# Output-stage semaphores out_add and out_stored counted from a base of one, with their initial increments and waits on every engine

A Trainium2 kernel in raw Bass, reviewed for correctness before it was run.

## The reference

~~~python
import numpy as np
import jax
import jax.numpy as jnp
def _softmax(x, axis=-1):
    return jax.nn.softmax(x, axis=axis)
def _gelu(x):
    return jax.nn.gelu(x, approximate=True)
def _silu(x):
    return jax.nn.silu(x)
def _sigmoid(x):
    return jax.nn.sigmoid(x)
def _layernorm(x, axis=-1, eps=1e-05):
    m = jnp.mean(x, axis=axis, keepdims=True)
    v = jnp.var(x, axis=axis, keepdims=True)
    return (x - m) / jnp.sqrt(v + eps)
def _scatter_add(tgt, idx, src, axis=0):
    return tgt.at[idx].add(src)
def _segment_sum(src, seg, n):
    return jax.ops.segment_sum(src, seg, n)
kernel_name = 'mk_adj_ffn_d1_adj_r2_c25afa'
def setup_inputs(seed: int=0):
    np.random.seed(seed)
    _w = jnp.asarray
    def _rec_inputs():
        import jax
        import jax.numpy as jnp
        _gk = jax.random.key(seed)
        x = 7.22e-05 + 1 * jax.random.normal(jax.random.fold_in(_gk, 1), (16, 512, 128), jnp.float32)
        _a = jax.random.bernoulli(jax.random.fold_in(_gk, 2), 0.00390625, (512, 512))
        _a = jnp.logical_or(_a, jnp.swapaxes(_a, -1, -2))
        _a = jnp.logical_or(_a, jnp.eye(512, dtype=bool))
        _af = _a.astype(jnp.float32)
        _af = _af * jax.random.uniform(jax.random.fold_in(_gk, 3), (512, 512), jnp.float32, 0.05, 0.000976562)
        adj = _af
        return (x, adj)
    x, adj = _rec_inputs()
    def _L0_gnn_setup():
        import jax, jax.numpy as jnp
        import numpy as np
        N_STEPS = 8
        SPATIAL_SCALE = 1.0
        key = jax.random.key(seed)
        ks = jax.random.split(key, 6)
        B, N, D = (32, 512, 128)
        x = jax.random.normal(ks[0], (B, N, D), dtype=jnp.float32)
        adj_mx = jax.random.uniform(ks[1], (N, N), dtype=jnp.float32) / N
        alpha_train = jnp.ones((N,), dtype=jnp.float32)
        w = jnp.eye(D, dtype=jnp.float32) + 0.01 * jax.random.normal(ks[2], (D, D), dtype=jnp.float32)
        d = jax.random.uniform(ks[3], (D,), dtype=jnp.float32)
        fc_in_w = jax.random.normal(ks[4], (D, D), dtype=jnp.float32) * (1.0 / np.sqrt(D))
        fc_in_b = jnp.zeros((D,), dtype=jnp.float32)
        return {'x': x, 'adj_mx': adj_mx, 'alpha_train': alpha_train, 'w': w, 'd': d, 'fc_in_w': fc_in_w, 'fc_in_b': fc_in_b, 'vt': 0}
    _L0_gnn_all = _L0_gnn_setup()
    _L0_gnn_in = {k: v for k, v in _L0_gnn_all.items() if k in ('alpha_train', 'w', 'd', 'fc_in_w', 'fc_in_b')}
    del _L0_gnn_all
    def _L0_ffn_setup():
        import jax, jax.numpy as jnp
        import numpy as np
        NUM_EXPERTS = 8
        TOP_K = 2
        B, S, D = (8, 4096, 128)
        def _moe(tokens, router_w, w1, b1, w2, b2):
            N = tokens.shape[0]
            E = router_w.shape[0]
            logits = tokens.astype(jnp.float32) @ router_w.astype(jnp.float32).T
            probs = jax.nn.softmax(logits, axis=-1)
            rw, re = jax.lax.top_k(probs, TOP_K)
            if TOP_K > 1:
                rw = rw / jnp.maximum(rw.sum(-1, keepdims=True), 1e-12)
            rw = rw.astype(tokens.dtype)
            combine = jnp.zeros((N, E), tokens.dtype).at[jnp.arange(N)[:, None], re].set(rw)
            out = tokens
            for e in range(E):
                h = jax.nn.gelu(tokens @ w1[e] + b1[e], approximate=False)
                y = h @ w2[e] + b2[e]
                out = out + combine[:, e:e + 1] * y
            return out
        key = jax.random.key(seed)
        ks = jax.random.split(key, 4)
        scale = 1.0 / np.sqrt(D).astype(np.float32)
        return {'input_embeddings': jax.random.normal(ks[0], (B, S, D), jnp.float32), 'router_w': jax.random.normal(ks[1], (NUM_EXPERTS, D), jnp.float32) * scale, 'w1': jax.random.normal(ks[2], (NUM_EXPERTS, D, D), jnp.float32) * scale, 'b1': jnp.zeros((NUM_EXPERTS, D), jnp.float32), 'w2': jax.random.normal(ks[3], (NUM_EXPERTS, D, D), jnp.float32) * scale, 'b2': jnp.zeros((NUM_EXPERTS, D), jnp.float32)}
    _L0_ffn_all = _L0_ffn_setup()
    _L0_ffn_in = {k: v for k, v in _L0_ffn_all.items() if k in ('router_w', 'w1', 'b1', 'w2', 'b2')}
    del _L0_ffn_all
    return {'x': x, 'adj': adj, 'L0_gnn_alpha_train': _L0_gnn_in['alpha_train'], 'L0_gnn_w': _L0_gnn_in['w'], 'L0_gnn_d': _L0_gnn_in['d'], 'L0_gnn_fc_in_w': _L0_gnn_in['fc_in_w'], 'L0_gnn_fc_in_b': _L0_gnn_in['fc_in_b'], 'L0_ffn_router_w': _L0_ffn_in['router_w'], 'L0_ffn_w1': _L0_ffn_in['w1'], 'L0_ffn_b1': _L0_ffn_in['b1'], 'L0_ffn_w2': _L0_ffn_in['w2'], 'L0_ffn_b2': _L0_ffn_in['b2']}
def reference(x, adj, L0_gnn_alpha_train, L0_gnn_w, L0_gnn_d, L0_gnn_fc_in_w, L0_gnn_fc_in_b, L0_ffn_router_w, L0_ffn_w1, L0_ffn_b1, L0_ffn_w2, L0_ffn_b2):
    import jax
    import jax.numpy as jnp
    def _L0_gnn_ref(x, adj_mx, alpha_train, w, d, fc_in_w, fc_in_b, vt):
        import jax, jax.numpy as jnp
        import numpy as np
        N_STEPS = 8
        SPATIAL_SCALE = 1.0
        x0 = jax.lax.stop_gradient(x)
        h = jnp.einsum('bnd,ed->bne', x, fc_in_w) + fc_in_b
        alph = jax.nn.sigmoid(alpha_train)[:, None]
        d_clamped = jnp.clip(d, 0.0, 1.0)
        w_eff = w * d_clamped @ w.T
        dt = jnp.float32(SPATIAL_SCALE / N_STEPS)
        def euler_step(h, _):
            ax = jnp.einsum('nm,bmd->bnd', adj_mx, h)
            f = alph * 0.5 * (ax - h) + h @ w_eff - h + x0
            return (h + dt * f, None)
        h, _ = jax.lax.scan(euler_step, h, None, length=N_STEPS)
        return h
    def _L0_ffn_ref(input_embeddings, router_w, w1, b1, w2, b2):
        import jax, jax.numpy as jnp
        import numpy as np
        NUM_EXPERTS = 8
        TOP_K = 2
        B, S, D = (8, 4096, 128)
        def _moe(tokens, router_w, w1, b1, w2, b2):
            N = tokens.shape[0]
            E = router_w.shape[0]
            logits = tokens.astype(jnp.float32) @ router_w.astype(jnp.float32).T
            probs = jax.nn.softmax(logits, axis=-1)
            rw, re = jax.lax.top_k(probs, TOP_K)
            if TOP_K > 1:
                rw = rw / jnp.maximum(rw.sum(-1, keepdims=True), 1e-12)
            rw = rw.astype(tokens.dtype)
            combine = jnp.zeros((N, E), tokens.dtype).at[jnp.arange(N)[:, None], re].set(rw)
            out = tokens
            for e in range(E):
                h = jax.nn.gelu(tokens @ w1[e] + b1[e], approximate=False)
                y = h @ w2[e] + b2[e]
                out = out + combine[:, e:e + 1] * y
            return out
        b, s, d = input_embeddings.shape
        tokens = input_embeddings.reshape(b * s, d)
        return _moe(tokens, router_w, w1, b1, w2, b2).reshape(b, s, d)
    x = x + _L0_gnn_ref(_layernorm(x, axis=-1), adj, L0_gnn_alpha_train, L0_gnn_w, L0_gnn_d, L0_gnn_fc_in_w, L0_gnn_fc_in_b, 0)
    x = x + _L0_ffn_ref(_layernorm(x, axis=-1), L0_ffn_router_w, L0_ffn_w1, L0_ffn_b1, L0_ffn_w2, L0_ffn_b2)
    return x
_drawn_inputs = setup_inputs
def setup_inputs(seed=0):
    import zlib
    import numpy as np
    out = dict(_drawn_inputs(seed))
    spreads = {'L0_gnn_alpha_train': (1.0, 0.6),
     'L0_gnn_fc_in_b': (0.0, 0.1),
     'L0_ffn_b1': (0.0, 0.446),
     'L0_ffn_b2': (0.0, 0.307)}
    factors = {'adj': 3.03}
    for name, (base, spread) in spreads.items():
        noise = np.random.default_rng([zlib.crc32(name.encode()), seed]).standard_normal(out[name].shape)
        drawn = base * np.exp(spread * noise) if base else spread * noise
        out[name] = jnp.asarray(drawn.astype(out[name].dtype))
    for name, factor in factors.items():
        out[name] = (out[name] * factor).astype(out[name].dtype)
    return out
~~~

## The kernel before

This version passed the check below.

Parts that the change does not touch are left out, as marked.

~~~python
import concourse.bass as bass
from concourse import mybir
from contextlib import ExitStack
from math import comb as binomial
FP32 = mybir.dt.float32
F32R = mybir.dt.float32r
I32 = mybir.dt.int32
ALU = mybir.AluOpType
ACT = mybir.ActivationFunctionType
AX = mybir.AxisListType
P = 128
STEPS = 8
DT = 1.0 / STEPS
EPS = 1e-5
BABY = 3
LAG = 3
RING = 4
def build(nc, x, adj, alpha, w, d, fc_w, fc_b, router_w, w1, b1, w2, b2, out):
    B, N, D = x.shape
    E = router_w.shape[0]
    NT = N // P
    GB = 2
    GROUPS = B // GB
    T = NT * GB
    ITEMS = GB * E
    W = GB * D
    C = 2 * E
    K = STEPS + 1
    assert D == P and K == BABY * BABY and N == 512
    ctx = ExitStack()
    with ctx:
        def sb(name, shape, dt=FP32):
            return ctx.enter_context(nc.sbuf_tensor(name, shape, dt))
        def sem(name):
            return ctx.enter_context(nc.semaphore(name))
# ... lines 36 to 45 left out
        LT = sb("LT", [P, BABY, 2, NT, N], F32R)
        M = sb("M", [P, 2, BABY, BABY, D], F32R)
# ... lines 48 to 61 left out
        GT = sb("GT", [P, GB, BABY, 2, N], F32R)
        y2s = GT[:, 0, :, :, :].rearrange("p i s n -> p (i s n)")[:, 0:2 * T * D] \
            .rearrange("p (s t b c) -> p s t b c", s=2, t=NT, b=GB)
        y1s = GT[:, 1, :, :, :].rearrange("p i s n -> p (i s n)")[:, 0:2 * T * D] \
            .rearrange("p (s t b c) -> p s t b c", s=2, t=NT, b=GB)
        Q = sb("Q", [P, BABY, NT, GB, D])
        y1 = Q[:, 2]
        w12_raw = Q[:, 0:2].rearrange("p k t b c -> p k (t b) c")
        scr = sb("scr", [P, 3, K, D])
        RP = scr[:, 0]
        SK = scr[:, 1]
        crep = scr[:, 2]
        x1 = scr[:, 0, 0:T, :].rearrange("p (t b) c -> p t b c", b=GB)
        z = scr[:, 1, 0:T, :].rearrange("p (t b) c -> p t b c", b=GB)
        res = scr[:, 2, 0:T, :].rearrange("p (t b) c -> p t b c", b=GB)
        bn = sb("bn", [P, 2, T, 6])
        mv = sb("mv", [P, 2, 3, T])
        ve = sb("ve", [P, 2, T])
        rstd = sb("rstd", [P, 2, T])
        zT = sb("zT", [P, 2, GB, N], F32R)
        rt = sb("rt", [P, 6, T, E])
        rm = sb("rm", [P, 10, T])
        cc = sb("cc", [P, T, C])
        combT = sb("combT", [C, GB, N], F32R)
        work = sb("work", [P, 5, N])
        hid = work[:, 0:2]
        scaled = work[:, 2:5]
        Lnat = work[:, 0:4]
        scs = sb("scs", [P, RING, 2, N], F32R)
        Lns = scs[:, :, :, :].rearrange("p r s n -> p s r n")
        yT = sb("yT", [P, N])
        outs = sb("outs", [P, GB, NT, D])
        bank = [ctx.enter_context(nc.psum_tensor(f"bank{i}", [P, 512], FP32)) for i in range(8)]
        rows_in, w_in, adj_in, w12_in, b2_in = (sem(n) for n in ("rows_in", "w_in", "adj_in", "w12_in", "b2_in"))
        pool_const, pool_own = sem("pool_const"), sem("pool_own")
        rows_t, w_t, cols_ready, sig_exp = sem("rows_t"), sem("w_t"), sem("cols_ready"), sem("sig_exp")
        set_own = sem("set_own")
        lnat_ready, lnat_hi, lnat_lo = sem("lnat_ready"), sem("lnat_hi"), sem("lnat_lo")
        wt_ready, weff_mm = sem("wt_ready"), sem("weff_mm")
        pow_mm, pow_ready = sem("pow_mm"), sem("pow_ready")
        lt_mm, lt_hi, lt_lo = sem("lt_mm"), sem("lt_hi"), sem("lt_lo")
        fr_mm, crep_mm, crep_ready = sem("fr_mm"), sem("crep_mm"), sem("crep_ready")
        m_sum, m_hi, m_lo = sem("m_sum"), sem("m_hi"), sem("m_lo")
        v1_ready, v2_mm, v2_read = sem("v1_ready"), sem("v2_mm"), sem("v2_read")
        wsp_hi, wsp_lo = sem("wsp_hi"), sem("wsp_lo")
        small_ready = sem("small_ready")
        x_in = sem("x_in")
        ln_own = [sem("ln1_own"), sem("ln2_own")]
        ln_ve = [sem("ln1_ve"), sem("ln2_ve")]
        ln_rstd = [sem("ln1_rstd"), sem("ln2_rstd")]
        x0_ready, x0_hi, x0_lo = sem("x0_ready"), sem("x0_hi"), sem("x0_lo")
        x0t_mm, x0t_hi, x0t_lo = sem("x0t_mm"), sem("x0t_hi"), sem("x0t_lo")
        gt_mm, gt_hi, gt_lo = sem("gt_mm"), sem("gt_hi"), sem("gt_lo")
        q_mm, q_ready = sem("q_mm"), sem("q_ready")
        y2_hi, y2_lo = sem("y2_hi"), sem("y2_lo")
        y1_mm, y1_add = sem("y1_mm"), sem("y1_add")
        y1_hi, y1_lo = sem("y1_hi"), sem("y1_lo")
        xq_ready = sem("xq_ready")
        h8_mm, x1_add = sem("h8_mm"), sem("x1_add")
        z_ready, res_ready = sem("z_ready"), sem("res_ready")
        zt_mm, zt_hi, zt_lo = sem("zt_mm"), sem("zt_hi"), sem("zt_lo")
        lg_mm, rt_own, rt_pre, rt_exp, comb_ready = (sem(n) for n in ("lg_mm", "rt_own", "rt_pre", "rt_exp", "comb_ready"))
        ct_mm, ct_copied = sem("ct_mm"), sem("ct_copied")
        up_mm, gelu_done, rep_mm, sc_ready = sem("up_mm"), sem("gelu_done"), sem("rep_mm"), sem("sc_ready")
        sc_hi, sc_lo, down_mm = sem("sc_hi"), sem("sc_lo"), sem("down_mm")
        yt_copied, ot_mm, out_add = sem("yt_copied"), sem("ot_mm"), sem("out_add")
        out_stored = sem("out_stored")
        LN_OWN = T + 2
        RT_OWN = 22
        GT_BANK = [2, 3, 0, 1]
        Y1_BANK = [2, 3, 0, 1]
        H8_BANK = [4, 5, 6, 7]
        UP_BANK, REP_BANK, SUM_BANK = [4, 5], [6, 7], [0, 1]
        ZT_BANK, OT_BANK, LG_BANK, CT_BANK = [3, 2], [2, 3], 4, [5, 6]
        x_v = x.rearrange("(g b) (t p) c -> g b p t c", b=GB, p=P)
        out_v = out.rearrange("(g b) (t p) c -> g b p t c", b=GB, p=P)
        def of_group(v, g, b):
            return v[bass.ds(g, 1), b, :, :, :].rearrange("o p t c -> p (o t) c")
        block = ctx.enter_context(nc.Block())
        @block.sync
        def _(sp):
            for k, v in ((B1_COL, b1), (RT_COL, router_w)):
                sp.dma_start(rows[k:k + E, :], v).then_inc(rows_in, 16)
            sp.dma_start(rows[A_COL:A_COL + NT, :], alpha.rearrange("(t p) -> t p", p=P)).then_inc(rows_in, 16)
            for k, v in ((D_COL, d), (FB_COL, fc_b)):
                sp.dma_start(rows[k:k + 1, :], v.rearrange("(o p) -> o p", o=1)).then_inc(rows_in, 16)
            sp.dma_start(w_raw[:, 0, :], w).then_inc(w_in, 16)
            sp.dma_start(w_raw[:, 1, :], fc_w).then_inc(w_in, 16)
            def load_x(g):
                for b in range(GB):
                    sp.dma_start(xg[:, :, b, :], of_group(x_v, g, b)).then_inc(x_in, 16)
            def store(h):
                for b in range(GB):
                    sp.wait_ge(out_add, GB * h + b + 1)
                    sp.dma_start(of_group(out_v, h, b), outs[:, b, :, :]).then_inc(out_stored, 16)
            load_x(0)
            sp.dma_start(w12_raw[:, 0], w1.rearrange("e c f -> c e f")).then_inc(w12_in, 16)
            sp.dma_start(w12_raw[:, 1], w2.rearrange("e f c -> f e c")).then_inc(w12_in, 16)
            for r in (0, E):
                sp.dma_start(b2_raw[r:r + E, :], b2).then_inc(b2_in, 16)
            def iteration(g, first=False, last=False):
                if not last:
                    sp.wait_ge(xq_ready, g + 1)
                    load_x(g + 1)
                if not first:
                    store(g - 1)
            iteration(0, first=True)
            with sp.Fori(1, GROUPS - 1) as g:
                iteration(g)
            iteration(GROUPS - 1, last=True)
            store(GROUPS - 1)
            sp.wait_ge(out_stored, 32 * GROUPS)
        @block.gpsimd
        def _(pool):
            nc.gpsimd.memset(ident[:, :], 0.0).then_inc(pool_own, 1)
            pool.wait_ge(pool_own, 1)
            nc.gpsimd.affine_select(out=ident[:, :], in_=ident[:, :], compare_op=ALU.not_equal, fill=1.0,
                                    base=0, pattern=[[-1, P]], channel_multiplier=1).then_inc(pool_const, 1)
            nc.gpsimd.memset(sel_raw[:, :, :], 0.0).then_inc(pool_own, 1)
            for r in range(2):
                pool.wait_ge(pool_own, 2 + r)
                nc.gpsimd.affine_select(out=sel_raw[:, :, :], in_=sel_raw[:, :, :], compare_op=ALU.not_equal,
                                        fill=1.0, base=-r * E, pattern=[[-1, E], [0, P]],
                                        channel_multiplier=1).then_inc(pool_own, 1)
            nc.gpsimd.iota(rank_i[:, :, :], pattern=[[0, T], [-1, E]], base=E, channel_multiplier=0)
            nc.gpsimd.memset(nhalf[:, :], -0.5).then_inc(pool_own, 1)
            pool.wait_ge(pool_own, 5)
            nc.gpsimd.tensor_copy(rank[:, :, :], rank_i[:, :, :]).then_inc(pool_const, 1)
            def inverse_root(n, g):
                pool.wait_ge(ln_ve[n], g + 1)
                nc.gpsimd.tensor_tensor(rstd[:, n, :], ve[:, n, :], nhalf[:, :], ALU.pow).then_inc(ln_rstd[n], 1)
            def low_x0(g):
                pool.wait_ge(x0_hi, g + 1)
                nc.gpsimd.tensor_tensor(x0s[:, 1], x0[:, :, :, :], x0s[:, 0].bitcast(FP32),
                                        ALU.subtract).then_inc(x0_lo, 1)
            def item_low(h, i):
                pool.wait_ge(sc_hi, ITEMS * h + i + 1)
                nc.gpsimd.tensor_tensor(scs[:, i % RING, 1, :], scaled[:, i % 3, :],
                                        scs[:, i % RING, 0, :].bitcast(FP32), ALU.subtract).then_inc(sc_lo, 1)
            def residual(h):
                pool.wait_ge(z_ready, h + 1)
                pool.wait_ge(out_add, GB * h)
                nc.gpsimd.tensor_tensor(res, x1, z, ALU.add).then_inc(res_ready, 1)
            inverse_root(0, 0)
            low_x0(0)
            for k in range(2):
                pool.wait_ge(wsp_hi, k + 1)
                nc.gpsimd.tensor_tensor((w1s, w2s)[k][:, 1], w12_raw[:, k],
                                        (w1s, w2s)[k][:, 0].bitcast(FP32), ALU.subtract).then_inc(wsp_lo, 1)
            def iteration(g, first=False, last=False):
                if not first:
                    residual(g - 1)
                pool.wait_ge(q_ready, T * g + T)
                nc.gpsimd.tensor_tensor(Q[:, 0], Q[:, 0], xg[:, :, :, :], ALU.add).then_inc(xq_ready, 1)
                if not last:
                    inverse_root(0, g + 1)
                    low_x0(g + 1)
                if first:
                    inverse_root(1, g)
                else:
                    for i in range(ITEMS):
                        item_low(g - 1, i)
                        if i == 3:
                            inverse_root(1, g)
            iteration(0, first=True)
            with pool.Fori(1, GROUPS - 1) as g:
                iteration(g)
            iteration(GROUPS - 1, last=True)
            residual(GROUPS - 1)
            for i in range(ITEMS):
                item_low(GROUPS - 1, i)
        @block.scalar
        def _(act):
            act.dma_start(Lnat, adj.rearrange("(t p) m -> p t m", p=P)).then_inc(adj_in, 16)
            def high(dst, src):
                return nc.scalar.activation(dst, src, ACT.Copy)
            act.wait_ge(cols_ready, 1)
            nc.scalar.activation(node[:, 0, :], cols[:, A_COL:A_COL + NT], ACT.Exp, scale=-1.0).then_inc(sig_exp, 1)
            def high_x0(g):
                act.wait_ge(x0_ready, g + 1)
                high(x0s[:, 0], x0[:, :, :, :]).then_inc(x0_hi, 1)
            act.wait_ge(lnat_ready, 1)
            high(Lns[:, 0], Lnat).then_inc(lnat_hi, 1)
            for k in range(BABY):
                for a in range(NT):
                    act.wait_ge(lt_mm, NT * k + a + 1)
                    high(LT[:, k, 0, a, :], bank[4 + a][:, :]).then_inc(lt_hi, 1)
                if k == 0:
                    high_x0(0)
                if k == 1:
                    act.wait_ge(w12_in, 32)
                    high(w1s[:, 0], w12_raw[:, 0]).then_inc(wsp_hi, 1)
                    high(w2s[:, 0], w12_raw[:, 1]).then_inc(wsp_hi, 1)
                    act.wait_ge(pool_own, 5)
                    high(sel[:, :, :], sel_raw[:, :, :]).then_inc(small_ready, 1)
            act.wait_ge(m_sum, BABY)
            high(M[:, 0], SK.rearrange("p (j i) c -> p j i c", i=BABY)).then_inc(m_hi, 1)
            def copy_sum(h, b):
                act.wait_ge(down_mm, ITEMS * h + E * (b + 1))
                if b:
                    act.wait_ge(ot_mm, GB * h + b)
                high(yT[:, :], bank[SUM_BANK[b]][:, :]).then_inc(yt_copied, 1)
            def high_z(g, b):
                act.wait_ge(zt_mm, GB * g + b + 1)
                high(zT[:, 0, b, :], bank[ZT_BANK[b]][:, :]).then_inc(zt_hi, 1)
            def route_exp(h):
# ... lines 268 to 320 left out
            iteration(0, first=True)
            with act.Fori(1, GROUPS - 1) as g:
                iteration(g)
            iteration(GROUPS - 1, last=True)
            route_exp(GROUPS - 1)
            copy_comb(GROUPS - 1)
            experts(GROUPS - 1)
        @block.vector
        def _(dve):
# ... lines 330 to 436 left out
                    src = bank[c][:, r * D:(r + 1) * D]
                    if k == STEPS:
                        last = v.tensor_copy(SK[:, k, :], src)
                    else:
                        last = v.scalar_tensor_tensor(out=SK[:, k, :], in0=src, scalar=float(binomial(STEPS, k)),
                                                      in1=ident_dt[:, :] if k == STEPS - 1 else SK[:, k, :],
                                                      op0=ALU.mult, op1=ALU.add)
                last.then_inc(m_sum, 1)
            cj = crep.rearrange("p (j i) c -> p j i c", i=BABY)
            for i in (1, 2):
                for t in range(NT):
                    last = v.scalar_tensor_tensor(out=bias[:, t], in0=cj[:, :, i, :], scalar=node[:, 3 + i, t:t + 1],
                                                  in1=cj[:, :, 0, :] if i == 1 else bias[:, t],
                                                  op0=ALU.mult, op1=ALU.add)
                step(last)
            dve.wait_ge(m_hi, 1)
            low(M[:, 1], SK.rearrange("p (j i) c -> p j i c", i=BABY), M[:, 0]).then_inc(m_lo, 1)
            for a in range(NT):
                low_lt(2, a)
            def route(h):
                cnt = [0]
                def step(ins):
                    cnt[0] += 1
                    ins.then_inc(rt_own, 1)
                    dve.wait_ge(rt_own, RT_OWN * h + cnt[0])
                def per_token(k):
                    return rm[:, k, :].unsqueeze(2).to_broadcast([P, T, E])
                def before_exp():
                    dve.wait_ge(lg_mm, h + 1)
                    lg = bank[LG_BANK][:, 0:T * C].rearrange("p (t s e) -> p t e s", s=2, e=E)
                    step(v.tensor_reduce(rt[:, 2], lg, AX.X, ALU.add))
                    step(v.tensor_reduce(rm[:, 0, :], rt[:, 2], AX.X, ALU.max))
                    v.tensor_tensor(rt[:, 0], rt[:, 2], per_token(0), ALU.subtract).then_inc(rt_pre, 1)
                def first_largest(prob, mark, k):
                    step(v.tensor_reduce(rm[:, k, :], prob, AX.X, ALU.max))
                    step(v.tensor_tensor(rt[:, 5], prob, per_token(k), ALU.is_equal))
                    step(v.tensor_tensor(rt[:, 5], rt[:, 5], rank[:, :, :], ALU.mult))
                    step(v.tensor_reduce(rm[:, 9, :], rt[:, 5], AX.X, ALU.max))
                    return v.tensor_tensor(mark, rt[:, 5], per_token(9), ALU.is_equal)
                def after_exp():
                    dve.wait_ge(rt_exp, h + 1)
                    step(v.tensor_reduce(rm[:, 1, :], rt[:, 1], AX.X, ALU.add))
                    step(v.reciprocal(rm[:, 2, :], rm[:, 1, :]))
                    step(v.tensor_tensor(rt[:, 0], rt[:, 1], per_token(2), ALU.mult))
                    step(first_largest(rt[:, 0], rt[:, 3], 3))
                    step(v.scalar_tensor_tensor(out=rt[:, 2], in0=rt[:, 3], scalar=-2.0, in1=rt[:, 0],
                                                op0=ALU.mult, op1=ALU.add))
                    step(first_largest(rt[:, 2], rt[:, 4], 4))
                    v.tensor_tensor(rt[:, 3], rt[:, 3], rt[:, 4], ALU.add)
                    step(v.tensor_tensor(rm[:, 5, :], rm[:, 3, :], rm[:, 4, :], ALU.add))
                    step(v.tensor_scalar(rm[:, 6, :], rm[:, 5, :], 1e-12, None, ALU.max))
                    step(v.reciprocal(rm[:, 7, :], rm[:, 6, :]))
                    step(v.tensor_tensor(rt[:, 5], rt[:, 3], rt[:, 0], ALU.mult))
                    step(v.tensor_tensor(rt[:, 4], rt[:, 5], per_token(7), ALU.mult))
                    step(v.tensor_copy(cc[:, :, 0:E].bitcast(F32R), rt[:, 4]))
                    v.tensor_tensor(cc[:, :, E:C], rt[:, 4], cc[:, :, 0:E], ALU.subtract).then_inc(comb_ready, 1)
                    assert cnt[0] == RT_OWN, cnt[0]
                return before_exp, after_exp
            def low_z(g, b):
                dve.wait_ge(zt_hi, GB * g + b + 1)
                low(zT[:, 1, b, :], bank[ZT_BANK[b]][:, :], zT[:, 0, b, :]).then_inc(zt_lo, 1)
            def add_out(h, b):
                dve.wait_ge(ot_mm, GB * h + b + 1)
                dve.wait_ge(res_ready, h + 1)
                dve.wait_ge(out_stored, 32 * h)
                v.tensor_tensor(outs[:, b, :, :], bank[OT_BANK[b]][:, :].rearrange("p (t c) -> p t c", c=D),
                                res[:, :, b, :], ALU.add).then_inc(out_add, 1)
            def scale_item(h, i):
                dve.wait_ge(gelu_done, ITEMS * h + i + 1)
                dve.wait_ge(rep_mm, ITEMS * h + i + 1)
                if i >= 3:
                    dve.wait_ge(sc_lo, ITEMS * h + i - 2)
                v.tensor_tensor(scaled[:, i % 3, :], hid[:, i % 2, :], bank[REP_BANK[i % 2]][:, :],
                                ALU.mult).then_inc(sc_ready, 1)
            def norm_x1(g, part):
                if part < 4:
                    if part == 0:
                        dve.wait_ge(x1_add, NT * g + NT)
                    for t in (2 * part, 2 * part + 1):
                        ln_stats(1, g, x1, t)
                elif part == 4:
                    ln_var(1, g)
                elif part < 10:
                    if part == 6:
                        dve.wait_ge(ln_rstd[1], g + 1)
                    if part >= 6:
                        for t in (2 * (part - 6), 2 * (part - 6) + 1):
                            last = ln_scale(1, z, x1, t)
                        if part == 9:
                            last.then_inc(z_ready, 1)
            def experts(h, g=None):
                for i in range(ITEMS):
                    scale_item(h, i)
                    if g is not None:
                        norm_x1(g, i)
                    if i == E + 5:
                        add_out(h, 0)
                    if i == E + 7 and g is not None:
                        low_z(g, 0)
                if g is not None:
                    low_z(g, 1)
                add_out(h, 1)
            def iteration(g, first=False, last=False):
                if not first:
                    before_exp, after_exp = route(g - 1)
                for b in range(GB):
                    dve.wait_ge(x0t_hi, GB * g + b + 1)
                    low(GT[:, b, 0, 1, :], bank[b][:, :], GT[:, b, 0, 0, :]).then_inc(x0t_lo, 1)
                for k in range(2 * GB):
                    if k == 3 and not first:
                        before_exp()
                    dve.wait_ge(gt_hi, 2 * GB * g + k + 1)
                    low(GT[:, k // 2, 1 + k % 2, 1, :], bank[GT_BANK[k]][:, :],
                        GT[:, k // 2, 1 + k % 2, 0, :]).then_inc(gt_lo, 1)
                if not first:
                    after_exp()
                def low_y2(p):
                    dve.wait_ge(y2_hi, 2 * g + p + 1)
                    low(y2s[:, 1, 2 * p:2 * p + 2], Q[:, 2, 2 * p:2 * p + 2],
                        y2s[:, 0, 2 * p:2 * p + 2]).then_inc(y2_lo, 1)
                if first:
                    dve.wait_ge(wsp_lo, 2)
                for i in range(T):
                    dve.wait_ge(q_mm, T * g + i + 1)
                    src = bank[GT_BANK[i % 4]][:, 0:BABY * D].rearrange("p (j c) -> p j c", c=D)
                    v.tensor_tensor(Q[:, :, i % NT, i // NT, :], src, bias[:, i % NT], ALU.add).then_inc(q_ready, 1)
                    if i == T - 2:
                        low_y2(0)
                low_y2(1)
# ... lines 566 to 594 left out
            iteration(0, first=True)
            with dve.Fori(1, GROUPS - 1) as g:
                iteration(g)
            iteration(GROUPS - 1, last=True)
            before_exp, after_exp = route(GROUPS - 1)
            before_exp()
            after_exp()
            experts(GROUPS - 1)
        @block.tensor
        def _(pe):
# ... lines 605 to 610 left out
            R = NT + E + 2 + E
# ... lines 612 to 636 left out
            pe.matmul(bank[3][:, :], RP[:, 4, :], RP[:, 1:5, :], start=True, stop=True).then_inc(pow_mm, 1)
            power_tile(1, 2)
            power_tile(1, 3)
            pe.wait_ge(pow_ready, 4)
            for c in range(BABY):
                pe.matmul(bank[c][:, 0:BABY * D], cols[:, FB_COL:FB_COL + 1].to_broadcast([P, P]),
                          RP[:, BABY * c:BABY * (c + 1), :], start=True, stop=True).then_inc(crep_mm, 1)
            pe.wait_ge(v1_ready, 1)
            for t in range(NT):
                for m in range(NT):
                    for s in range(2):
                        last = pe.matmul(bank[3][:, 2 * t:2 * t + 2], LT[:, 0, s, m, t * P:(t + 1) * P],
                                         ones_v[:, m, :], start=(m == 0 and s == 0), stop=(m == NT - 1 and s == 1))
            last.then_inc(v2_mm, 1)
            pe.wait_ge(lt_lo, 2 * NT)
            for a in range(NT):
                power_tile(2, a)
            for c in range(BABY):
                pe.wait_ge(crep_ready, c + 1)
                pe.matmul(bank[c][:, 0:BABY * D], w_raw[:, 1, :], RP[:, BABY * c:BABY * (c + 1), :],
                          start=True, stop=True).then_inc(fr_mm, 1)
            def transpose_x0(g, first):
                pe.wait_ge(x0_ready, g + 1)
                for b in range(GB):
                    if first:
                        pe.wait_ge(m_sum, b + 1)
                    for t in range(NT):
                        last = pe.transpose(bank[b][:, t * P:(t + 1) * P], x0[:, t, b, :], ident[:, :])
                    last.then_inc(x0t_mm, 1)
            def nodes_product(g, k):
                b, pw = k // 2, k % 2
                for t in range(NT):
                    wh, wl = x0s[:, 0, t, b, :], x0s[:, 1, t, b, :]
                    last = mm3(bank[GT_BANK[k]][:, :], wh, wl, LT[:, pw, 0, t, :], LT[:, pw, 1, t, :],
                               t == 0, t == NT - 1)
                last.then_inc(gt_mm, 1)
            def horner(src, banks, done, g, ready):
                for p in range(2):
                    pe.wait_ge(ready, 2 * g + p + 1)
                    for t in range(NT):
                        yield p, t
                        for m in (2 * p, 2 * p + 1):
                            c = slice(t * P, (t + 1) * P)
                            last = mm3(bank[banks[t]][:, 0:W], LT[:, 2, 0, m, c], LT[:, 2, 1, m, c],
                                       src[:, 0, m], src[:, 1, m], m == 0, m == NT - 1)
                        if p == 1:
                            last.then_inc(done, 1)
            def logits(h):
                pe.wait_ge(zt_lo, GB * h + GB)
                for t in range(T):
                    for s in range(2):
                        c = slice((t // GB) * P, (t // GB + 1) * P)
                        last = pe.matmul(bank[LG_BANK][:, t * C:(t + 1) * C], zT[:, s, t % GB, c], rts[:, :],
                                         start=(s == 0), stop=(s == 1))
                last.then_inc(lg_mm, 1)
            def transpose_comb(h):
                pe.wait_ge(comb_ready, h + 1)
                for b in range(GB):
                    for t in range(NT):
                        last = pe.transpose(bank[CT_BANK[b]][0:C, t * P:(t + 1) * P], cc[:, t * GB + b, :], ident[:, :])
                    last.then_inc(ct_mm, 1)
            def transpose_z(g, b, h=None):
                pe.wait_ge(z_ready, g + 1)
                if b == 1 and h is not None:
                    pe.wait_ge(out_add, GB * h + 1)
                for t in range(NT):
                    last = pe.transpose(bank[ZT_BANK[b]][:, t * P:(t + 1) * P], z[:, t, b, :], ident[:, :])
                last.then_inc(zt_mm, 1)
            def transpose_out(h, b, g=None):
                pe.wait_ge(yt_copied, GB * h + b + 1)
                if b == 1 and g is not None:
                    pe.wait_ge(zt_lo, GB * g + 1)
                for t in range(NT):
                    last = pe.transpose(bank[OT_BANK[b]][:, t * P:(t + 1) * P], yT[:, t * P:(t + 1) * P], ident[:, :])
                last.then_inc(ot_mm, 1)
            def experts(h, g=None):
                for s in range(ITEMS + LAG):
                    if s < ITEMS:
                        b, e = s // E, s % E
                        if s >= 2:
                            pe.wait_ge(gelu_done, ITEMS * h + s - 1)
                        elif g is not None:
                            pe.wait_ge(x1_add, NT * g + s + 1)
                        mm3(bank[UP_BANK[s % 2]][:, :], w1s[:, 0, e, :], w1s[:, 1, e, :],
                            zT[:, 0, b, :], zT[:, 1, b, :], True, True).then_inc(up_mm, 1)
                        if s >= 2:
                            pe.wait_ge(sc_ready, ITEMS * h + s - 1)
                        elif g is not None:
                            pe.wait_ge(x1_add, NT * g + s + 3)
                        pe.matmul(bank[REP_BANK[s % 2]][:, :], sel[:, e, :], combT[:, b, :],
                                  start=True, stop=True).then_inc(rep_mm, 1)
                    if s == ITEMS - 1 and g is not None:
                        transpose_z(g, 1, h)
                    i = s - LAG
                    if i >= 0:
                        b, e = i // E, i % E
                        dst = bank[SUM_BANK[b]][:, :]
                        if e == 0:
                            for k in range(2):
                                pe.matmul(dst, b2s[:, k, :], combT[:, b, :], start=(k == 0), stop=False)
                        pe.wait_ge(sc_lo, ITEMS * h + i + 1)
                        mm3(dst, w2s[:, 0, e, :], w2s[:, 1, e, :], scs[:, i % RING, 0, :], scs[:, i % RING, 1, :],
                            False, e == E - 1).then_inc(down_mm, 1)
                    if s == E + LAG + 1:
                        transpose_out(h, 0)
                    if s == E + LAG + 2 and g is not None:
                        transpose_z(g, 0)
                transpose_out(h, 1, g)
            def iteration(g, first=False):
                transpose_x0(g, first)
                pe.wait_ge(x0_lo, g + 1)
                for k in range(2 * GB):
                    if k == 0 and first:
                        pe.wait_ge(m_sum, BABY)
                    if k == 1 and first:
                        pe.wait_ge(v2_read, 1)
                    if k == 0 and not first:
                        pe.wait_ge(zt_lo, GB * g)
                    if k == 1 and not first:
                        pe.wait_ge(out_add, GB * (g - 1))
                    if k >= 2:
                        pe.wait_ge(x0t_lo, GB * g + k - 1)
                    nodes_product(g, k)
                    if k == 1 and not first:
                        logits(g - 1)
                if first:
                    pe.wait_ge(m_lo, 1)
                for i in range(T):
                    b, t = i // NT, i % NT
                    pe.wait_ge(gt_lo, 2 * GB * g + max(2 * b + 2, min(i + 1, 2 * GB)))
                    if i >= 4:
                        pe.wait_ge(q_ready, T * g + i - 3)
                    dst = bank[GT_BANK[i % 4]][:, 0:BABY * D]
                    c = slice(t * P, (t + 1) * P)
                    for k in range(BABY):
                        last = mm3(dst, GT[:, b, k, 0, c], GT[:, b, k, 1, c], M[:, 0, :, k, :], M[:, 1, :, k, :],
                                   k == 0, k == BABY - 1)
                    last.then_inc(q_mm, 1)
                if first:
                    pe.wait_ge(lt_lo, BABY * NT)
                else:
                    transpose_comb(g - 1)
                for p, t in horner(y2s, Y1_BANK, y1_mm, g, y2_lo):
                    if p == 0 and t >= 2:
                        pe.wait_ge(q_ready, T * g + NT + t + 1)
                if not first:
                    pe.wait_ge(ct_copied, GB * g)
                for _ in horner(y1s, H8_BANK, h8_mm, g, y1_lo):
                    pass
                if first:
                    for b in range(GB):
                        transpose_z(g, b)
                else:
                    experts(g - 1, g)
            iteration(0, first=True)
            with pe.Fori(1, GROUPS - 1) as g:
                iteration(g)
            iteration(GROUPS - 1)
            logits(GROUPS - 1)
            transpose_comb(GROUPS - 1)
            pe.wait_ge(small_ready, 2)
            pe.wait_ge(ct_copied, GB * GROUPS)
            experts(GROUPS - 1)
_INS = ['x', 'adj', 'L0_gnn_alpha_train', 'L0_gnn_w', 'L0_gnn_d', 'L0_gnn_fc_in_w', 'L0_gnn_fc_in_b',
        'L0_ffn_router_w', 'L0_ffn_w1', 'L0_ffn_b1', 'L0_ffn_w2', 'L0_ffn_b2']
def kernel(**inputs):
    import numpy as _np
    import concourse.bacc as _bacc
    from concourse import mybir as _mybir
    from concourse.bass_utils import run_bass_kernel_spmd as _run
    nc = _bacc.Bacc("TRN2", target_bir_lowering=False, num_devices=1)
    arrays, args = {}, []
    for name in _INS:
        a = _np.ascontiguousarray(inputs[name])
        arrays[f"in_{name}_dram"] = a
        args.append(nc.dram_tensor(f"in_{name}_dram", a.shape, _mybir.dt.from_np(a.dtype), kind="ExternalInput").ap())
    shape = arrays["in_x_dram"].shape
    args.append(nc.dram_tensor("out_0_dram", shape, _mybir.dt.float32, kind="ExternalOutput").ap())
    build(nc, *args)
    r = _run(nc, [arrays], core_ids=[0])
    return r.results[0]["out_0_dram"]
~~~

## The change

The two semaphores of the output stage, `out_add` and `out_stored`, now start from one instead of zero. The sync engine posts one increment on each at the top of its program, and every wait on either semaphore is raised by one. The waits of the first group thus ask for a real count instead of zero, while the schedule, buffers and arithmetic stay as they were.

~~~diff
--- before.py
+++ after.py
@@ -123,9 +123,10 @@
         lg_mm, rt_own, rt_pre, rt_exp, comb_ready = (sem(n) for n in ("lg_mm", "rt_own", "rt_pre", "rt_exp", "comb_ready"))
         ct_mm, ct_copied = sem("ct_mm"), sem("ct_copied")
         up_mm, gelu_done, rep_mm, sc_ready = sem("up_mm"), sem("gelu_done"), sem("rep_mm"), sem("sc_ready")
         sc_hi, sc_lo, down_mm = sem("sc_hi"), sem("sc_lo"), sem("down_mm")
-        yt_copied, ot_mm, out_add = sem("yt_copied"), sem("ot_mm"), sem("out_add")
+        yt_copied, ot_mm = sem("yt_copied"), sem("ot_mm")
+        out_add = sem("out_add")
         out_stored = sem("out_stored")
         LN_OWN = T + 2
         RT_OWN = 22
         GT_BANK = [2, 3, 0, 1]
@@ -139,8 +140,10 @@
             return v[bass.ds(g, 1), b, :, :, :].rearrange("o p t c -> p (o t) c")
         block = ctx.enter_context(nc.Block())
         @block.sync
         def _(sp):
+            sp.sem_inc(out_add, 1)
+            sp.sem_inc(out_stored, 1)
             for k, v in ((B1_COL, b1), (RT_COL, router_w)):
                 sp.dma_start(rows[k:k + E, :], v).then_inc(rows_in, 16)
             sp.dma_start(rows[A_COL:A_COL + NT, :], alpha.rearrange("(t p) -> t p", p=P)).then_inc(rows_in, 16)
             for k, v in ((D_COL, d), (FB_COL, fc_b)):
@@ -151,9 +154,9 @@
                 for b in range(GB):
                     sp.dma_start(xg[:, :, b, :], of_group(x_v, g, b)).then_inc(x_in, 16)
             def store(h):
                 for b in range(GB):
-                    sp.wait_ge(out_add, GB * h + b + 1)
+                    sp.wait_ge(out_add, 1 + GB * h + b + 1)
                     sp.dma_start(of_group(out_v, h, b), outs[:, b, :, :]).then_inc(out_stored, 16)
             load_x(0)
             sp.dma_start(w12_raw[:, 0], w1.rearrange("e c f -> c e f")).then_inc(w12_in, 16)
             sp.dma_start(w12_raw[:, 1], w2.rearrange("e f c -> f e c")).then_inc(w12_in, 16)
@@ -169,9 +172,9 @@
             with sp.Fori(1, GROUPS - 1) as g:
                 iteration(g)
             iteration(GROUPS - 1, last=True)
             store(GROUPS - 1)
-            sp.wait_ge(out_stored, 32 * GROUPS)
+            sp.wait_ge(out_stored, 1 + 32 * GROUPS)
         @block.gpsimd
         def _(pool):
             nc.gpsimd.memset(ident[:, :], 0.0).then_inc(pool_own, 1)
             pool.wait_ge(pool_own, 1)
@@ -199,9 +202,9 @@
                 nc.gpsimd.tensor_tensor(scs[:, i % RING, 1, :], scaled[:, i % 3, :],
                                         scs[:, i % RING, 0, :].bitcast(FP32), ALU.subtract).then_inc(sc_lo, 1)
             def residual(h):
                 pool.wait_ge(z_ready, h + 1)
-                pool.wait_ge(out_add, GB * h)
+                pool.wait_ge(out_add, 1 + GB * h)
                 nc.gpsimd.tensor_tensor(res, x1, z, ALU.add).then_inc(res_ready, 1)
             inverse_root(0, 0)
             low_x0(0)
             for k in range(2):
@@ -497,9 +500,9 @@
                 low(zT[:, 1, b, :], bank[ZT_BANK[b]][:, :], zT[:, 0, b, :]).then_inc(zt_lo, 1)
             def add_out(h, b):
                 dve.wait_ge(ot_mm, GB * h + b + 1)
                 dve.wait_ge(res_ready, h + 1)
-                dve.wait_ge(out_stored, 32 * h)
+                dve.wait_ge(out_stored, 1 + 32 * h)
                 v.tensor_tensor(outs[:, b, :, :], bank[OT_BANK[b]][:, :].rearrange("p (t c) -> p t c", c=D),
                                 res[:, :, b, :], ALU.add).then_inc(out_add, 1)
             def scale_item(h, i):
                 dve.wait_ge(gelu_done, ITEMS * h + i + 1)
@@ -697,9 +700,9 @@
                     last.then_inc(ct_mm, 1)
             def transpose_z(g, b, h=None):
                 pe.wait_ge(z_ready, g + 1)
                 if b == 1 and h is not None:
-                    pe.wait_ge(out_add, GB * h + 1)
+                    pe.wait_ge(out_add, 1 + GB * h + 1)
                 for t in range(NT):
                     last = pe.transpose(bank[ZT_BANK[b]][:, t * P:(t + 1) * P], z[:, t, b, :], ident[:, :])
                 last.then_inc(zt_mm, 1)
             def transpose_out(h, b, g=None):
@@ -752,9 +755,9 @@
                         pe.wait_ge(v2_read, 1)
                     if k == 0 and not first:
                         pe.wait_ge(zt_lo, GB * g)
                     if k == 1 and not first:
-                        pe.wait_ge(out_add, GB * (g - 1))
+                        pe.wait_ge(out_add, 1 + GB * (g - 1))
                     if k >= 2:
                         pe.wait_ge(x0t_lo, GB * g + k - 1)
                     nodes_product(g, k)
                     if k == 1 and not first:
~~~

## The check

The check is the build for the chip, then a run in the instruction-level simulator with its race detector on. The run must end, and the outputs must be finite and agree with the reference within bounds. The ways it can end:

A. it passes
B. a data race: two accesses to the same memory (SBUF, PSUM or DRAM) that nothing orders, a PSUM bank conflict among them
C. a semaphore race: a wait that different increments can meet, or an increment or clear that is not ordered with a wait and can change what the wait sees
D. deadlock or hang: instructions wait on each other for ever, whether the build finds the cycle, the simulator stops, or the run times out
E. NaN or inf turns up in an output or on the way
F. wrong values: finite, but they differ from the reference by more than the check allows
G. a read of memory that was never written or still holds another tile's data, or an access out of bounds
H. the build refuses the kernel: no space, an operand or instruction that the hardware rules do not allow, or a check of the builder such as low-precision accumulation
I. the chip stops the program with an error

## The review, before the run

With x of shape (16, 512, 128), B = 16, GB = 2, GROUPS = 8, E = 8 and ITEMS = 16. No data instruction changes. The risk lies in the count and order of two semaphores.

**Count of `out_add`.** SP adds 1, and DVE adds 1 in each `add_out(h, b)`, so the final value is 17. All visible waits were raised:
- `store`: `1 + GB * h + b + 1`.
- `residual`: `1 + GB * h`.
- `transpose_z`: `1 + GB * h + 1`.
- PE `iteration` at k == 1: `1 + GB * (g - 1)`.

The last store (h = 7, b = 1) waits for 17, which is exactly reached.

**Count of `out_stored`.** SP adds 1, then there are sixteen store DMAs of 16 each, giving 257. `add_out` waits for `1 + 32 * h`, at most 225. The final wait is `1 + 32 * GROUPS` = 257, which needs every store. The old final value was 256, so no new order of magnitude appears.

**Can a DVE increment stand in for SP's on `out_add`?** DVE's first increment is in `add_out(0, 0)`, behind `res_ready >= 1`. Pool posts `res_ready` only after `pool.wait_ge(out_add, 1 + GB * h)` with h = 0, which only SP's increment can meet. DVE also waits for `out_stored >= 1`, which SP posts after its `out_add` increment. SP's increment is therefore ordered before every DVE increment by a wait, not by timing.

**Can a later count meet a wait early?**
- `residual(h)`: `add_out(h, 0)` needs the `res_ready` that follows this wait, so the value is at most 1 + 2h.
- PE at k == 1 of trip g: `add_out(g-1, 0)` needs `ot_mm` from a later `transpose_out`, so the value is at most 1 + 2(g-1).
- `transpose_z(g, 1, h)`: `add_out(h, 1)` needs `transpose_out(h, 1, g)`, which is later on PE. The value 2h + 2 means exactly that `add_out(h, 0)` is done.
- `store`: DVE may be one ahead, but its increments come in program order, as before.

**Mixed sources on `out_stored`.** The first store DMA is issued after `sp.wait_ge(out_add, 2)`. That needs `add_out(0, 0)`, which itself waited for `out_stored >= 1`. SP's increment has thus been observed before any DMA can increment. At `add_out(h, 0)` the most that can be posted is 1 + 32h, so partial DMA increments cannot replace a missing store. At `add_out(h, 1)` the DMA for b = 0 may be in flight, but the level was already reached at b = 0, and that DMA reads the other half of `outs`.

**Deadlock.** The two `sem_inc` instructions stand before any SP wait and depend on nothing. Pool, PE and DVE in the first group find their base of one at once. The rest of the wait graph is the old one, with both sides shifted by one.

**Buffers and banks.** The protections have the same strength:
- `outs` against the previous store: `out_stored`.
- `res` against the previous add: `out_add` in `residual`.
- Bank 2 between output, z and node product: `transpose_z` uses `ZT_BANK[1]` = 2, which is `OT_BANK[0]`.
- Bank 3: `out_add` before `nodes_product(g, 1)`, and `zt_lo` before `transpose_out(h, 1, g)`.

**Omitted lines.** An unraised wait there would pass one count early. The users of `outs`, `res` and banks 2 and 3 that need these semaphores are all in view: the stores, the residual, the output add and the PE writes.

**Numerics, uninitialised reads and shapes.** No operand, shape, dtype or order of arithmetic changes. Splitting the declaration keeps the semaphore count.

**Least trusted place.** `sp.sem_inc(out_stored, 1)` is on a semaphore that DMAs also increment. The Trainium skill's "DMA: Bandwidth & Descriptors" page advises a dedicated DMA semaphore that is 0 at first DMA use, with waits at multiples of 16. The waits here are 1 + 32h. The arithmetic is sound, since the base is fixed and observed before the first store. A builder or simulator that enforces the rule literally would object; no line shown suggests that it does, and each DMA still increments by 16.

Chances: A 84%, B 2%, C 6%, D 2%, E 0.5%, F 1%, G 0.5%, H 3%, I 1%.

Forecast: A

## The result

The version passed the check.

## Which parts matter

Each of these was run through the same check:

- the change without its part at lines 127 to 127 (from `yt_copied, ot_mm, out_add = sem("yt_copied"), sem("ot_mm"), sem("out_a`) of the kernel before: passed the check
- the change without its part at lines 155 to 173 (from `sp.wait_ge(out_add, GB * h + b + 1)`) of the kernel before: read memory that it had not written, or went out of bounds ("RuntimeError: Attempt to read data for sbuf tensor outs (id: 46) accessed memory that's uninitialized")
- the change without its part at lines 701 to 756 (from `pe.wait_ge(out_add, GB * h + 1)`) of the kernel before: failed with a data race ("PsumBankConflict: PSUM bank conflict (core 0): PE WRITE(bank2) and the earlier DVE READ(bank2) both use PSUM bank 2, partitions 0-31, and nothing orders them: the earlier instruction is DVE instruction #307 and engine PE is only synchronized with DVE instructions through #306. Two engines may not access one 2048-byte PSUM bank within the same 32-partition quadrant at the same time, reads included and whether or not their bytes overlap (here partitions 0-127 on DVE and 0-127 on PE): the bank is one single-ported RAM per partition and the hardware does not")

## Why

The change shifts two counters by one at every place shown that uses them. It holds because the offset is one fixed increment, posted before any real one, and every wait shown was raised by the same amount.

**The base comes first.** `sp.sem_inc(out_add, 1)` and `sp.sem_inc(out_stored, 1)` stand before any SP wait. DVE's first `out_add` increment, in `add_out(0, 0)`, is behind `dve.wait_ge(res_ready, h + 1)`. Pool posts `res_ready` only after `pool.wait_ge(out_add, 1 + GB * h)`, which at h = 0 only SP's increment can meet. The first store DMA is issued by SP after both increments. No wait can therefore be met by a DVE or DMA increment in place of the base. By the same trace, dropping the `out_add` increment would hang: Pool stands at that wait with `res_ready` behind it, PE stands at its k == 1 wait in group 1, and DVE's first increment lies behind the `res_ready` that is never posted (not run).

**The store.** `sp.wait_ge(out_add, 1 + GB * h + b + 1)` asks for 2 at h = 0, b = 0, which is the base plus `add_out(0, 0)`. The run that left out lines 155 to 173 kept `GB * h + b + 1`, which is 1. SP's own increment meets that, so the DMA reads `outs` before anything has written it. The message agrees: "Attempt to read data for sbuf tensor outs (id: 46) accessed memory that's uninitialized".

**Bank 2.** `transpose_z(g, 1, h)` writes `ZT_BANK[1]` = 2, which `add_out(h, 0)` reads as `OT_BANK[0]`. The raised wait `1 + GB * h + 1` needs that add. The old 2h + 1 is met by the base and the 2h adds of earlier groups. The newest DVE step that PE is then seen to have waited for is in `sc_ready`: at s = 15 it has waited for items 0 to 13 (the `z_ready` it also waits for is posted earlier, at part 9). `scale_item(h, 13)` is directly followed by `add_out(h, 0)`, since `norm_x1` does nothing at part 13. That fits the report, in which PE is synchronized through #306 and the unordered read is #307. This run also kept the old wait at k == 1. That wait guards bank 3, so the report on bank 2 points to `transpose_z`.

**Places argued from the code only (each not run alone).**
- At k == 1, the old `GB * (g - 1)` would be met after `add_out(g - 2, 0)`, while `add_out(g - 2, 1)` may still read bank 3.
- In `residual`, the old `GB * h` would be met after `add_out(h - 1, 0)`, so Pool could overwrite `res` under `add_out(h - 1, 1)`.
- In `add_out`, the old `32 * h` would be one count short of all stores landed.
- The final wait, 1 + 32 * 8 = 257, needs all sixteen stores. The second run listed also kept the old 256, but that run failed on `outs`, so it says nothing about the final wait.

Splitting the declaration line has no effect: the run without it passed.

The evidence does not isolate these four waits or the two `sem_inc` lines. What the omitted lines hold is covered only by the pass itself.

## On a chip

The Trainium skill's "DMA: Bandwidth & Descriptors" page asks that a DMA semaphore be dedicated, be 0 at first DMA use and be waited on at multiples of 16. `out_stored` starts at 1 and is waited on at `1 + 32 * h`, so a simulator pass leaves open whether a chip run accepts that; by the code alone the count is sound. Nothing shown is a chip run.

## The review in hindsight

The forecast was right. The deciding step was to ask whether a DVE increment could stand in for SP's, and to close it by a wait: "Pool posts `res_ready` only after `pool.wait_ge(out_add, 1 + GB * h)` with h = 0, which only SP's increment can meet." The second step was to ask of the `out_add` waits, and of the `out_stored` wait in `add_out`, whether a later count could meet them early, which the code shown rules out.

The bank 2 line was well placed. It named `ZT_BANK[1]` = 2 = `OT_BANK[0]`, and the run without the PE part failed on that bank. The store wait, which another run shows to be needed, was also listed and counted to 17.

One sentence went further than its ground: "The users of `outs`, `res` and banks 2 and 3 that need these semaphores are all in view". With lines omitted on ScalarE, DVE and PE this could not be proved by reading. The pass bears it out for this check, but it was an assumption and could have been marked as one.

The doubt about a DMA semaphore with a base of 1 was named with its rule and left at a small chance, which fits what the check then showed.

## What to carry to other kernels

When a semaphore's starting count is moved, list every wait on it on every engine and raise each by the same amount. A wait left behind is met one increment early: in the runs above this gave an uninitialised read in one place and a PSUM bank conflict in another. Then find the wait that orders the base increment before the first real one, and compute the largest value possible at each wait. For a semaphore that DMAs increment, check the base against the skill's rule of 0 at first use as a separate question.
